# A change to a kernel

A Trainium2 kernel in raw Bass. Each change is traced through the code before it is run; then its result is given, and at the end why.

## The inputs

From the reference program:

~~~python
kernel_name = 'mk_macaron_d1_jaxref_r8_2dbc9f'
~~~

The reference program's inputs, by name, type and shape:

~~~text
L0_attn_q: float32 [2, 512, 512]
L0_attn_w_qkv: float32 [6144, 512]
L0_attn_w_dense: float32 [512, 4096]
L0_ffn_gate_w: float32 [16, 512]
L0_ffn_w_gate_up: float32 [16, 256, 512]
L0_ffn_w_down: float32 [16, 512, 128]
L0_ffn_shared_w_gate_up: float32 [1024, 512]
L0_ffn_shared_w_down: float32 [512, 512]
~~~

## The kernel

This version passes the check below. Parts that the changes do not touch are left out, as marked.

~~~python
from contextlib import ExitStack
from collections import namedtuple
import concourse.bass as bass
from concourse import mybir
F32 = mybir.dt.float32
F32R = mybir.dt.float32r
U32 = mybir.dt.uint32
I32 = mybir.dt.int32
ALU = mybir.AluOpType
ACT = mybir.ActivationFunctionType
AX_X = mybir.AxisListType.X
P = 128
BATCH, SEQ, HID = 2, 512, 512
TOK = BATCH * SEQ
TT = TOK // P
HC = HID // P
NEXP, INTER = 16, 128
NSH = 4
HALF = TT // BATCH
SLOTS = NSH * BATCH
BEFORE = 4
TILES = (2 * TOK + NEXP * (P - 1)) // P
WORDS = TILES // 4 + 1
LOADED_HALF = NEXP // 2 * 16
ROUNDED = 12582912.0
EARLY = (1, 8)
RING = 4
GU = HC * 2 * INTER
FRONT = 2 * INTER
FW = GU + HID
KV, G, D = 8, 4, 128
ST = SEQ // P
SCORE_SCALE = float(D) ** -0.5
MASKED = -1.0e30
EPS = 1e-5
TRI = [P * i * (i + 1) // 2 for i in range(ST + 1)]
COL = [0, 512, 896, 1152]
PARTS = ((0, 0), (0, 1), (1, 0))
def build(nc, x_in, ffn_w, gate_w, wq, wkv, wd, out):
    keep = ExitStack()
    with keep:
        def sb(name, shape, dt, stack=keep):
            return stack.enter_context(nc.sbuf_tensor(name, shape, dt))
        def pair(name, shape, stack=keep):
            return [sb(f"{name}_hi", shape, F32R, stack), sb(f"{name}_lo", shape, F32R, stack)]
        def sem(name):
            return keep.enter_context(nc.semaphore(name))
        def sems(prefix, names):
            return namedtuple("Sems", names)(*[sem(f"{prefix}_{n}") for n in names.split()])
        bank = [keep.enter_context(nc.psum_tensor(f"bank{i}", [P, 512], F32)) for i in range(8)]
        x = sb("x", [P, TT, HID], F32)
        xnT = pair("xnT", [P, HC, TOK])
        ident = sb("ident", [P, P], F32)
        gw_raw = sb("gw_raw", [P, HC, NEXP], F32)
# ... lines 55 to 66 left out
        earlier = sb("earlier", [P, NEXP, NEXP], F32)
# ... lines 68 to 139 left out
        x_rows = nc.dram_tensor("x_rows", [TILES * P, HID], F32).ap()
        y_rows = nc.dram_tensor("y_rows", [TILES * P, HID], F32).ap()
        loaded = sems("loaded", "x0 x1 x2 x3 gate q kv d")
        consts = sems("consts", "mem ident below earlier counts fold zero causal0 causal")
        NORMS = 3
        norm = [sems(f"norm{n}", "var root mul transposed hi lo") for n in range(NORMS)]
# ... lines 146 to 149 left out
        ffn = [sems(f"ffn{n}", "gu_hi gu_lo dn_hi dn_lo g_mm u_mm silu mul act_hi act_lo d_mm added")
               for n in range(2)]
# ... lines 152 to 157 left out
        att = sems("att", "w_hi w_lo proj_mm proj_hi proj_out s_mm masked exp inv normed t_mm t_hi t_lo "
                          "pv_mm pv_hi pv_lo o_mm added")
        stored = sem("stored")
        def wait(eng, s, value):
            if isinstance(value, int) and value <= 0:
                return
            eng.wait_ge(s, value)
        block = keep.enter_context(nc.Block())
        def down_weights(e):
            return wdn_late if e == NSH - 1 else wdn
        def norm_bank(n, t):
            if n == 1:
                return t if t < HALF else 2 * (t % 2)
            return 4 + t % 4
        def copies(n, k, count):
            return 16 * (n * len(range(k, TILES, RING)) + count)
        def places(eng, it, loads=False):
            word = eng.value_load(tile_w[0:1, bass.ds(it, 1)], min_val=0, max_val=NEXP ** (RING + 2) - 1)
            at = [(word >> 4 * k & NEXP - 1) * FW for k in range(RING + 2)]
            if not loads:
                return at, None
            return at, [((word >> 4 * k + 3 & 1) + 1) * LOADED_HALF for k in range(RING + 2)]
        def tile_steps(eng, step, loads=False):
            at, there = places(eng, 0, loads)
            for k in range(4):
                step(0, k, at, there)
            with eng.Fori(1, TILES // 4) as it:
                at, there = places(eng, it, loads)
                for k in range(4):
                    step(it, k, at, there)
            at, there = places(eng, TILES // 4, loads)
            for k in range(TILES % 4 + 1):
                step(TILES // 4, k, at, there)
        def exists(s, first, last):
            return first <= s <= last if isinstance(s, int) else True
        def att_slots(eng, slot):
            for k in range(8):
                slot(0, k)
            with eng.Fori(1, KV - 1) as g:
                for k in range(8):
                    slot(g, k)
            for k in range(8 + 1):
                slot(KV - 1, k)
        def att_tail(slot):
            for k in range(8 + 1, 8 + 5):
                slot(KV - 1, k)
        def o_bank(u):
            return bank[(0, 1, 3, 2)[u - UNITS - 1] if isinstance(u, int) and u > UNITS else 2]
        UNITS = KV * BATCH * G
        PROJ_AHEAD = 4
        QPOS = (0, 1, 3, 5)
        def qpos(u, r, among=QPOS):
            return r if isinstance(u, int) and u >= UNITS - G else among[r]
        XPOS = (None, 2, 4, 6)
        def first_cuts(cut, first=0, last=2 + G):
            flat = "p c d -> p (c d)"
            for n, (w, raw) in enumerate([(wks, raw_kv[:, 0]), (wvs, raw_kv[:, 1])]
                                         + [(wqs[r], raw_q[:, r]) for r in range(G)]):
                if first <= n < last:
                    cut(w[0][:].rearrange(flat), w[1][:].rearrange(flat), raw.rearrange(flat), n + 1)
        def cuts(g, k, cut):
            flat = "p c d -> p (c d)"
            base = 6 + 10 * g
            if k == 4:
                for r in range(G):
                    n = base + 3 + r if exists(8 * g + k, 0, UNITS - 9) else base + 1 + r
                    cut(wds[r][0][:], wds[r][1][:], raw_d[:, r], n)
            if exists(8 * g + k, 0, UNITS - 9):
                if k == 3:
                    cut(wks[0][:].rearrange(flat), wks[1][:].rearrange(flat), raw_kv[:, 0].rearrange(flat), base + 1)
                    cut(wvs[0][:].rearrange(flat), wvs[1][:].rearrange(flat), raw_kv[:, 1].rearrange(flat), base + 2)
                if 4 <= k <= 7:
                    r = k - 4
                    cut(wqs[r][0][:].rearrange(flat), wqs[r][1][:].rearrange(flat), raw_q[:, r].rearrange(flat),
                        base + 7 + r)
        @block.sync
        def _(sp):
            xv = x_in.rearrange("(t p) h -> p t h", p=P)
            for pair_at, s in enumerate((loaded.x0, loaded.x1, loaded.x2, loaded.x3)):
                part = slice(2 * pair_at, 2 * pair_at + 2)
                sp.dma_start(x[:, part, :], xv[:, part, :]).then_inc(s, 16)
            sp.dma_start(gw_raw[:], gate_w).then_inc(loaded.gate, 16)
            def load_shared(n, e):
                f = ffn[n]
                if e >= 2:
                    sp.wait_ge(f.dn_hi, e - 1)
                    sp.wait_ge(f.dn_lo, e - 1)
                sp.dma_start(raw_w[e % 2][:], ffn_w[NEXP + e]).then_inc(raw_loaded[e % 2], 16)
            def load_tile(n, it, k):
                j = 4 * it + k
                wait(sp, moe[n].x_mm, j - RING + 1)
                sp.dma_start(xn[:, k, :], x_rows[bass.ds(j * P, P), :]).then_inc(tile_in[k], 16)
            def store_tile(n, it, k):
                j = 4 * it + k
                sp.wait_ge(moe[n].y_out, j + 1)
                sp.dma_start(y_rows[bass.ds(j * P, P), :], xn[:, RING + k, :]).then_inc(tile_out[k], 16)
            def feed_forward(n):
                if n == 1:
                    sp.wait_ge(att.pv_mm, UNITS)
                for e in range(2):
                    load_shared(n, e)
                if n == 1:
                    sp.wait_ge(att.o_mm, UNITS)
                if n == 0:
                    sp.wait_ge(consts.zero, 1)
                    sp.dma_start(x_rows.rearrange("(j p) h -> p j h", p=P),
                                 experts[:, (NEXP - 1) * FW:(NEXP - 1) * FW + HID].unsqueeze(1).to_broadcast([P, TILES, HID])
                                 ).then_inc(route[n].cleared, 16)
                def load_expert(e):
                    sp.dma_start(experts[:, e * FW:(e + 1) * FW], ffn_w[e]).then_inc(moe[n].weights, 16)
                for e in range(NEXP // 2):
                    if n == 0 and e == 4:
                        load_shared(n, 2)
                    load_expert(e)
                if n == 1:
                    load_shared(n, 2)
                sp.wait_ge(moe[n].weights, LOADED_HALF)
                if n == 0:
                    sp.wait_ge(route[n].cleared, 16)
                for e in range(NEXP // 2, NEXP // 2 + EARLY[n]):
                    load_expert(e)
                sp.wait_ge(route[n].scattered, 2 * TT * 16)
                for k in range(4):
                    load_tile(n, 0, k)
                left = range(NEXP // 2 + EARLY[n], NEXP)
                for e in left[:1]:
                    load_expert(e)
                load_tile(n, 1, 0)
                for e in left[1:3]:
                    load_expert(e)
                load_tile(n, 1, 1)
                for e in left[3:]:
                    load_expert(e)
                for k in range(4):
                    store_tile(n, 0, k)
                    if k < 2:
                        load_tile(n, 1, k + 2)
                with sp.Fori(2, TILES // 4) as it:
                    for k in range(4):
                        load_tile(n, it, k)
                        store_tile(n, it - 1, k)
                last = TILES // 4
                for k in range(4):
                    if k < TILES % 4:
                        load_tile(n, last, k)
                    store_tile(n, last - 1, k)
                for k in range(TILES % 4):
                    if k == TILES % 4 - 2:
                        sp.wait_ge(moe[n].gu_mm, TILES)
                        load_shared(n, 3)
                    store_tile(n, last, k)
            feed_forward(0)
            sp.wait_ge(moe[0].y_mm, TILES)
            sp.dma_start(raw_kv[:], wkv[0]).then_inc(loaded.kv, 16)
            sp.dma_start(raw_q[:], wq[0]).then_inc(loaded.q, 16)
            sp.dma_start(raw_d[:], wd[0]).then_inc(loaded.d, 16)
            with sp.Fori(1, KV) as g:
                wait(sp, att.w_hi, 6 + 10 * (g - 1))
                wait(sp, att.w_lo, 6 + 10 * (g - 1))
                sp.dma_start(raw_kv[:], wkv[bass.ds(g, 1)].rearrange("a p k c d -> (a p) k c d")).then_inc(loaded.kv, 16)
                sp.dma_start(raw_q[:], wq[bass.ds(g, 1)].rearrange("a p r c d -> (a p) r c d")).then_inc(loaded.q, 16)
                wait(sp, att.w_hi, 6 + 10 * (g - 1) + 6)
                wait(sp, att.w_lo, 6 + 10 * (g - 1) + 6)
                sp.dma_start(raw_d[:], wd[bass.ds(g, 1)].rearrange("a p r h -> (a p) r h")).then_inc(loaded.d, 16)
            feed_forward(1)
            for t in range(TT):
                sp.wait_ge(ffn[1].added, HALF * (SLOTS - 2) + t + 1)
                sp.dma_start(out[t * P:(t + 1) * P, :], x[:, t, :]).then_inc(stored, 16)
            sp.wait_ge(stored, TT * 16)
        @block.gpsimd
        def _(pool):
            nc.gpsimd.memset(experts[:, (NEXP - 1) * FW:(NEXP - 1) * FW + HID], 0.0).then_inc(consts.zero, 1)
            nc.gpsimd.memset(ident[:], 0.0).then_inc(consts.mem, 1)
            nc.gpsimd.memset(ones[:], 1.0).then_inc(consts.mem, 1)
            nc.gpsimd.memset(below[:], 1.0).then_inc(consts.mem, 1)
            nc.gpsimd.memset(earlier[:], 1.0).then_inc(consts.mem, 1)
            nc.gpsimd.iota(counts_i[:], pattern=[[1, TILES + 3]], base=0, channel_multiplier=0).then_inc(consts.mem, 1)
            nc.gpsimd.memset(fold[:], 0.0).then_inc(consts.mem, 1)
            pool.wait_ge(consts.mem, 6)
            nc.gpsimd.affine_select(out=ident[:], in_=ident[:], compare_op=ALU.not_equal, fill=1.0, base=0,
                                    pattern=[[-1, P]], channel_multiplier=1).then_inc(consts.ident, 1)
            nc.gpsimd.affine_select(out=below[:], in_=below[:], compare_op=ALU.is_gt, fill=0.0, base=0,
                                    pattern=[[1, P]], channel_multiplier=-1).then_inc(consts.below, 1)
            nc.gpsimd.affine_select(out=earlier[:], in_=earlier[:], compare_op=ALU.is_gt, fill=0.0, base=0,
                                    pattern=[[1, NEXP], [-1, NEXP]], channel_multiplier=0).then_inc(consts.earlier, 1)
            for m in range(2):
                wait(pool, consts.fold, m)
                nc.gpsimd.affine_select(out=fold[:], in_=fold[:], compare_op=ALU.not_equal, fill=1.0, base=-m * NEXP,
                                        pattern=[[-1, NEXP]], channel_multiplier=1).then_inc(consts.fold, 1)
            nc.gpsimd.tensor_copy(counts[:], counts_i[:]).then_inc(consts.counts, 1)
            def low_gu(n, e):
                pool.wait_ge(ffn[n].gu_hi, e + 1)
                nc.gpsimd.tensor_tensor(wgu[1][:].rearrange("p c k i -> p (c k i)"), raw_w[e % 2][:, 0:GU],
                                        wgu[0][:].bitcast(F32).rearrange("p c k i -> p (c k i)"),
                                        ALU.subtract).then_inc(ffn[n].gu_lo, 1)
            def low_dn(n, e):
                pool.wait_ge(ffn[n].dn_hi, e + 1)
                nc.gpsimd.tensor_tensor(wdn[1][:], raw_w[e % 2][:, GU:FW], wdn[0][:].bitcast(F32),
                                        ALU.subtract).then_inc(ffn[n].dn_lo, 1)
            def routed(n):
                base = n * TILES
                def back(par, at, count):
                    pool.wait_ge(tile_part.back_hi, base + count)
                    nc.gpsimd.tensor_tensor(tback[par][1][:], experts[:, bass.ds(at + FRONT, GU - FRONT)],
                                            tback[par][0][:].bitcast(F32),
                                            ALU.subtract).then_inc(tile_part.back_lo, 1)
                def step(it, k, at, there):
                    j, par = 4 * it + k, k % 2
                    if exists(j, 0, TILES - 2):
                        back(1 - par, at[k + 2], j + 2)
                pool.wait_ge(route[n].table, 1)
                back(0, places(pool, 0)[0][1], 1)
                low_dn(n, BEFORE // 2)
                tile_steps(pool, step)
            def feed_forward(n):
                low_gu(n, 0)
                pool.wait_ge(route[n].rows, 1)
                if n == 0:
                    pool.wait_ge(route[n].cleared, 16)
                for t in range(TT):
                    for m in range(2):
                        nc.gpsimd.indirect_dma_start(
                            out=x_rows, out_offset=bass.IndirectOffsetOnAxis(ap=rows[:, t, m:m + 1], axis=0),
                            in_=xn[:, t, :], in_offset=None).then_inc(route[n].scattered, 16)
                routed(n)
                for k in range(RING):
                    pool.wait_ge(tile_out[k], copies(n + 1, k, 0))
                pool.wait_ge(moe[n].y_mm, TILES)
                for t in range(TT):
                    for m in range(2):
                        nc.gpsimd.indirect_dma_start(
                            out=yg[:, t, m, :], out_offset=None, in_=y_rows,
                            in_offset=bass.IndirectOffsetOnAxis(ap=rows[:, t, m:m + 1], axis=0)
                        ).then_inc(gathered[t], 16)
                    if n == 0 and t >= HALF - 1:
                        first_cuts(low_part, t - HALF + 1, t - HALF + 2)
            def slot(g, k):
                u = 8 * g + k
                r = k % 4
                if exists(u, 0, UNITS - 1):
                    for i in (3, 2, 0, 1):
                        if i == 3:
                            wait(pool, att.inv, u + 1)
                        s = sp_[k % 2][:, TRI[i]:TRI[i + 1]]
                        nc.gpsimd.tensor_tensor(s, s, pinv[k % 2][:, i:i + 1].to_broadcast([P, P * (i + 1)]),
                                                ALU.mult).then_inc(att.normed, 1)
                cuts(g, k, low_part)
            def low_part(hi, lo, raw, count):
                wait(pool, att.w_hi, count)
                nc.gpsimd.tensor_tensor(lo, raw, hi.bitcast(F32), ALU.subtract).then_inc(att.w_lo, 1)
            feed_forward(0)
            first_cuts(low_part, HALF + 1)
            nc.gpsimd.memset(causal[:], 0.0).then_inc(consts.causal0, 1)
            pool.wait_ge(consts.causal0, 1)
            nc.gpsimd.affine_select(out=causal[:, 384:512], in_=causal[:, 384:512], compare_op=ALU.is_ge, fill=MASKED,
                                    base=0, pattern=[[-1, P]], channel_multiplier=1).then_inc(consts.causal, 1)
            att_slots(pool, slot)
            feed_forward(1)
        @block.scalar
        def _(act):
            def roots(n, h):
                act.wait_ge(norm[n].var, h + 1)
                part = slice(HALF * h, HALF * h + HALF)
                nc.scalar.activation(root[:, part], rvar[:, part], ACT.Sqrt).then_inc(norm[n].root, 1)
            def turned_norm(n, h):
                for t in range(HALF * h, HALF * h + HALF):
                    act.wait_ge(norm[n].transposed, t + 1)
                    nc.scalar.activation(xnT[0][:, :, t * P:(t + 1) * P],
                                         bank[norm_bank(n, t)][:].rearrange("p (c t) -> p c t", c=HC),
                                         ACT.Copy).then_inc(norm[n].hi, 1)
            def router(n):
                for b in range(BATCH):
                    act.wait_ge(route[n].logits, b + 1)
                    nc.scalar.activation(logT[b], bank[1 + 2 * b][0:2 * NEXP, :],
                                         ACT.Copy).then_inc(route[n].out, 1)
            def weigh(n):
                act.wait_ge(route[n].sub, 1)
                nc.scalar.activation(ratio[:], below_top[:], ACT.Exp).then_inc(route[n].exp, 1)
            def cut_gu(n, e):
                f = ffn[n]
                act.wait_ge(raw_loaded[e % 2], 16 * (n * NSH // 2 + e // 2 + 1))
                wait(act, f.u_mm, 2 * e)
                nc.scalar.activation(wgu[0][:].rearrange("p c k i -> p (c k i)"), raw_w[e % 2][:, 0:GU],
                                     ACT.Copy).then_inc(f.gu_hi, 1)
            def cut_dn(n, e):
                f = ffn[n]
                if e < NSH - 1:
                    wait(act, f.d_mm, 4 * 2 * e)
                nc.scalar.activation(down_weights(e)[0][:], raw_w[e % 2][:, GU:FW], ACT.Copy).then_inc(f.dn_hi, 1)
            def gate(n, s):
                f = ffn[n]
                act.wait_ge(f.g_mm, s + 1)
                wait(act, f.act_lo, s - 1)
                if s == 1:
                    act.wait_ge(route[n].turned, 1)
                nc.scalar.activation(sg[s % 2][:], bank[s % 2][:], ACT.Silu).then_inc(f.silu, 1)
            def high(n, s):
                f = ffn[n]
                act.wait_ge(f.mul, s + 1)
                wait(act, f.d_mm, 4 * (s - 1))
                nc.scalar.activation(ab[s % 2][0][:], sg[s % 2][:], ACT.Copy).then_inc(f.act_hi, 1)
            def shared(n, first, last):
                for s in range(first, last):
                    gate(n, s)
                    if s % 2 and s // 2 + 1 < NSH:
                        cut_gu(n, s // 2 + 1)
                    if s == SLOTS - 3:
                        cut_dn(n, NSH - 1)
                    high(n, s)
                    if s == 2:
                        cut_dn(n, 1)
# ... lines 469 to 471 left out
                def turned(par, count):
                    act.wait_ge(m.x_mm, count)
                    nc.scalar.activation(xT[par][0][:].rearrange("p c t -> p (c t)"), bank[2 + par][:],
                                         ACT.Copy).then_inc(m.x_out, 1)
                def front(at):
                    nc.scalar.activation(tfront[0][:], experts[:, bass.ds(at, FRONT)],
                                         ACT.Copy).then_inc(tile_part.front_hi, 1)
                def back(par, at, there):
                    act.wait_ge(m.weights, there)
                    nc.scalar.activation(tback[par][0][:], experts[:, bass.ds(at + FRONT, GU - FRONT)],
                                         ACT.Copy).then_inc(tile_part.back_hi, 1)
# ... lines 483 to 506 left out
            def high_part(hi, lo, raw, count):
                nc.scalar.activation(hi, raw, ACT.Copy).then_inc(att.w_hi, 1)
            def attention():
                def high_parts(g, k):
                    u = 8 * g + k
                    if k == 3 and exists(u, 0, UNITS - 9):
                        act.wait_ge(loaded.kv, 16 * (g + 2))
                        act.wait_ge(att.proj_mm, PROJ_AHEAD + 7 * (2 * g) + XPOS[2] + 1)
                    if 4 <= k <= 7 and exists(u, 0, UNITS - 9):
                        act.wait_ge(loaded.q, 16 * (g + 2))
                        act.wait_ge(att.proj_mm, PROJ_AHEAD + 7 * (2 * g + (k - 1) // 4) + QPOS[(k - 1) % 4] + 1)
                    if k == 4:
                        act.wait_ge(loaded.d, 16 * (g + 1))
                        wait(act, att.o_mm, u - 4)
                    cuts(g, k, high_part)
                def turned_hi(u, n, lo_col, hi_col, b):
                    act.wait_ge(att.t_mm, 3 * u + n + 1)
                    if n == 0:
                        wait(act, att.pv_mm, u)
                    if n == 2:
                        nc.scalar.activation(pT_last[:], bank[b][:, hi_col - lo_col:hi_col - lo_col + P], ACT.Copy)
                    nc.scalar.activation(pT[0][:, lo_col:hi_col], bank[b][:, 0:hi_col - lo_col],
                                         ACT.Copy).then_inc(att.t_hi, 1)
                def query(src):
                    nc.scalar.activation(q_first[:], src[:, 0:P], ACT.Copy)
                    nc.scalar.activation(qT[0][:, P:], src[:, P:], ACT.Copy).then_inc(att.proj_hi, 1)
                def key(b):
                    nc.scalar.activation(k_first[b][:], bank[0][:, 0:P], ACT.Copy)
                    nc.scalar.activation(kT[b][0][:], bank[0][:], ACT.Copy).then_inc(att.proj_hi, 1)
                def value(b):
                    nc.scalar.activation(v_last[b][:], bank[0][:, 3 * P:], ACT.Copy)
                    nc.scalar.activation(vv[b][0][:, 0:3, :].rearrange("p c d -> p (c d)"), bank[0][:, 0:3 * P],
                                         ACT.Copy).then_inc(att.proj_hi, 1)
# ... lines 540 to 564 left out
                        turned_norm(1, 1)
                    if r in (1, 3) and exists(u, 0, UNITS - 5):
                        act.wait_ge(att.proj_mm, PROJ_AHEAD + 7 * quad + XPOS[r] + 1)
                        if r == 1:
                            key(1 - b)
                        else:
                            value(1 - b)
                    if k < 8:
                        high_parts(g, k)
                turned_norm(1, 0)
                act.wait_ge(att.proj_mm, 1)
                key(0)
                act.wait_ge(att.proj_mm, 3)
                query(bank[4])
                act.wait_ge(att.proj_mm, 4)
                value(0)
                att_slots(act, slot)
            def feed_forward(n):
                roots(2 * n, 0)
                if n == 1:
                    act.wait_ge(att.o_mm, UNITS)
                if n == 0:
                    act.wait_ge(loaded.gate, 16)
                    nc.scalar.activation(gw[:, :, 0, :], gw_raw[:], ACT.Copy).then_inc(route[n].gate_hi, 1)
                cut_gu(n, 0)
                turned_norm(2 * n, 0)
                roots(2 * n, 1)
                cut_dn(n, 0)
                turned_norm(2 * n, 1)
                shared(n, 0, 1)
                router(n)
                shared(n, 1, 2)
                weigh(n)
                shared(n, 2, BEFORE)
                gate(n, BEFORE)
                routed(n)
                high(n, BEFORE)
                shared(n, BEFORE + 1, SLOTS - 2)
                if n == 0:
                    act.wait_ge(loaded.kv, 16)
                    first_cuts(high_part, 0, 2)
                shared(n, SLOTS - 2, SLOTS - 1)
                if n == 0:
                    act.wait_ge(loaded.q, 16)
                    first_cuts(high_part, 2)
                gate(n, SLOTS - 1)
                if n == 0:
                    roots(1, 0)
                high(n, SLOTS - 1)
# ... lines 614 to 617 left out
        def _(dve):
            def statistics(n, h):
# ... lines 620 to 622 left out
                def then(ins):
                    count[0] += 1
                    ins.then_inc(norm_chain, 1)
                    dve.wait_ge(norm_chain, count[0])
                if n == 1:
                    dve.wait_ge(ffn[0].added, HALF * (SLOTS - 1 + h))
                if n == 2:
                    dve.wait_ge(att.added, UNITS - HALF * (1 - h))
                for t in range(HALF * h, HALF * h + HALF):
                    if n == 0 and t % 2 == 0:
                        dve.wait_ge((loaded.x0, loaded.x1, loaded.x2, loaded.x3)[t // 2], 16)
                    nc.vector.bn_stats(stats[:, t, :], x[:, t, :]).then_inc(norm_chain, 1)
                    count[0] += 1
                for t in range(HALF * h, HALF * h + HALF):
                    dve.wait_ge(norm_chain, count[0] - HALF + 1 + t % HALF)
                    nc.vector.bn_aggr(mv[:, t, :], stats[:, t, :]).then_inc(norm_chain, 1)
                count[0] += HALF
                dve.wait_ge(norm_chain, count[0])
                then(nc.vector.tensor_scalar(veps[:, part], mv[:, part, 1], EPS, None, ALU.add))
                nc.vector.reciprocal(rvar[:, part], veps[:, part]).then_inc(s.var, 1)
                return then
            def scaled(n, h, then):
                s = norm[n]
                part = slice(HALF * h, HALF * h + HALF)
                dve.wait_ge(s.root, h + 1)
                then(nc.vector.tensor_tensor(newt[:, part], root[:, part], root[:, part], ALU.mult))
                then(nc.vector.tensor_tensor(newt[:, part], newt[:, part], veps[:, part], ALU.mult))
                then(nc.vector.tensor_scalar(newt[:, part], newt[:, part], -0.5, 1.5, ALU.mult, ALU.add))
                then(nc.vector.tensor_tensor(rstd[:, part], newt[:, part], root[:, part], ALU.mult))
                for t in range(HALF * h, HALF * h + HALF):
                    nc.vector.tensor_scalar(xn[:, t, :], x[:, t, :], mv[:, t, 0:1], rstd[:, t:t + 1], ALU.subtract,
                                            ALU.mult).then_inc(s.mul, 1)
            def normalise(n, h):
                scaled(n, h, statistics(n, h))
            def turned_norm(n, h):
                s = norm[n]
                for t in range(HALF * h, HALF * h + HALF):
                    dve.wait_ge(s.hi, t + 1)
                    nc.vector.tensor_tensor(xnT[1][:, :, t * P:(t + 1) * P],
                                            bank[norm_bank(n, t)][:].rearrange("p (c t) -> p c t", c=HC),
                                            xnT[0][:, :, t * P:(t + 1) * P].bitcast(F32),
                                            ALU.subtract).then_inc(s.lo, 1)
            def router(n):
                s = route[n]
                count = [0]
                def then(ins):
                    count[0] += 1
                    ins.then_inc(s.chain, 1)
                    dve.wait_ge(s.chain, count[0])
                logits = bank[7][:, 0:TT * NEXP].rearrange("p (t e) -> p t e", e=NEXP)
                dve.wait_ge(s.turned, 1)
                then(nc.vector.tensor_copy(scores[:], logits))
                for t in range(TT):
                    last = nc.vector.max(top8[:, t, :], scores[:, t, :])
                then(last)
                for t in range(TT):
                    last = nc.vector.max_index(idx8[:, t, :], top8[:, t, :], scores[:, t, :])
                then(last)
                then(nc.vector.tensor_copy(idxf[:], idx8[:]))
                dve.wait_ge(consts.counts, 1)
                for m in range(2):
                    then(nc.vector.tensor_tensor(hot[:, m], counts[:, 0:NEXP].unsqueeze(1).to_broadcast([P, TT, NEXP]),
                                                 idxf[:, :, m:m + 1].to_broadcast([P, TT, NEXP]), ALU.is_equal))
                nc.vector.tensor_tensor(chosen[:], hot[:, 0], hot[:, 1], ALU.add).then_inc(s.chosen, 1)
                nc.vector.tensor_tensor(below_top[:], top8[:, :, 1], top8[:, :, 0], ALU.subtract).then_inc(s.sub, 1)
                return then
# ... lines 689 to 722 left out
            def low_gu(n, e):
                dve.wait_ge(ffn[n].gu_hi, e + 1)
                nc.vector.tensor_tensor(wgu[1][:].rearrange("p c k i -> p (c k i)"), raw_w[e % 2][:, 0:GU],
                                        wgu[0][:].bitcast(F32).rearrange("p c k i -> p (c k i)"),
                                        ALU.subtract).then_inc(ffn[n].gu_lo, 1)
            def low_dn(n, e):
                dve.wait_ge(ffn[n].dn_hi, e + 1)
                w = down_weights(e)
                nc.vector.tensor_tensor(w[1][:], raw_w[e % 2][:, GU:FW], w[0][:].bitcast(F32),
                                        ALU.subtract).then_inc(ffn[n].dn_lo, 1)
            def add_down(n, s):
                f = ffn[n]
                for t in range(HALF):
                    tile = HALF * (s % 2) + t
                    dve.wait_ge(f.d_mm, HALF * s + t + 1)
                    wait(dve, f.added, HALF * (s - 2) + t + 1)
                    if s >= SLOTS - 2:
                        dve.wait_ge(moe[n].added, 8 * (s % 2) + 4 * (t // 2) + 3 + t % 2)
                    nc.vector.scalar_tensor_tensor(out=x[:, tile, :], in0=bank[4 + t][:], scalar=0.5,
                                                   in1=x[:, tile, :], op0=ALU.mult, op1=ALU.add).then_inc(f.added, 1)
            def multiply(n, s):
                f = ffn[n]
                dve.wait_ge(f.silu, s + 1)
                dve.wait_ge(f.u_mm, s + 1)
                nc.vector.tensor_tensor(sg[s % 2][:], sg[s % 2][:], bank[2 + s % 2][:], ALU.mult).then_inc(f.mul, 1)
            def low(n, s):
                f = ffn[n]
                dve.wait_ge(f.act_hi, s + 1)
                nc.vector.tensor_tensor(ab[s % 2][1][:], sg[s % 2][:], ab[s % 2][0][:].bitcast(F32),
                                        ALU.subtract).then_inc(f.act_lo, 1)
            def shared(n, first, last):
                for s in range(first, last):
                    if s == 1:
                        low_gu(n, 1)
                    multiply(n, s)
                    if s % 2 and s != 1 and s // 2 + 1 < NSH:
                        low_gu(n, s // 2 + 1)
                    low(n, s)
                    if s == SLOTS - 3:
                        low_dn(n, NSH - 1)
                    if s:
                        add_down(n, s - 1)
                    if s == 2:
                        low_dn(n, 1)
# ... lines 767 to 769 left out
                def turned(par, count):
                    dve.wait_ge(m.x_out, count)
                    nc.vector.tensor_tensor(xT[par][1][:].rearrange("p c t -> p (c t)"), bank[2 + par][:],
                                            xT[par][0][:].bitcast(F32).rearrange("p c t -> p (c t)"),
                                            ALU.subtract).then_inc(tile_part.x_lo, 1)
                def front(at, count):
                    dve.wait_ge(tile_part.front_hi, base + count)
                    nc.vector.tensor_tensor(tfront[1][:], experts[:, bass.ds(at, FRONT)],
                                            tfront[0][:].bitcast(F32), ALU.subtract).then_inc(tile_part.front_lo, 1)
# ... lines 779 to 799 left out
            def combine(n, t):
                for m in range(2):
                    for tile in (t, t + 1):
                        if m == 0:
                            dve.wait_ge(gathered[tile], 2 * 16 * (n + 1))
                            dve.wait_ge(ffn[n].added, HALF * (SLOTS - 4) + tile + 1)
                        wait(dve, moe[n].added, 2 * t + 2 * m - 1 + tile - t)
                        nc.vector.scalar_tensor_tensor(out=x[:, tile, :], in0=yg[:, tile, m, :],
                                                       scalar=wtop[:, tile, m:m + 1], in1=x[:, tile, :],
                                                       op0=ALU.mult, op1=ALU.add).then_inc(moe[n].added, 1)
            def attention():
                def turned_lo(u, n, lo_col, hi_col, b):
                    dve.wait_ge(att.t_hi, 3 * u + n + 1)
                    nc.vector.tensor_tensor(pT[1][:, lo_col:hi_col], bank[b][:, 0:hi_col - lo_col],
                                            pT[0][:, lo_col:hi_col].bitcast(F32), ALU.subtract).then_inc(att.t_lo, 1)
                def low(dst, src, hi, s):
                    nc.vector.tensor_tensor(dst, src, hi.bitcast(F32), ALU.subtract).then_inc(s, 1)
                after_statistics = []
                def slot(g, k):
# ... lines 819 to 842 left out
                    if exists(u, 5, UNITS + 4):
                        tile = (3, 4, 5, 6, 7, 0, 1, 2)[k % 8]
                        dve.wait_ge(att.o_mm, u - 4)
                        nc.vector.tensor_tensor(x[:, tile, :], o_bank(u)[:], x[:, tile, :], ALU.add).then_inc(att.added, 1)
                    if exists(u, 1, UNITS):
                        ru, bu = (k - 1) % 4, ((k - 1) // 4) % 2
# ... lines 849 to 854 left out
                    if exists(u, 0, UNITS - 5):
# ... lines 856 to 861 left out
                        if r == 3:
                            dve.wait_ge(att.proj_hi, 3 + 6 * quad + 5 + 1)
                            low(vv[1 - b][1][:, 0:3, :].rearrange("p c d -> p (c d)"), bank[0][:, 0:3 * P],
                                vv[1 - b][0][:, 0:3, :].rearrange("p c d -> p (c d)"), att.proj_out)
                dve.wait_ge(consts.causal, 1)
                dve.wait_ge(att.proj_hi, 1)
                low(kT[0][1][:], bank[0][:], kT[0][0][:], att.proj_out)
                dve.wait_ge(att.proj_mm, 2)
                nc.vector.tensor_copy(vT[:], bank[3][:]).then_inc(att.proj_out, 1)
                dve.wait_ge(att.proj_hi, 2)
                low(qT[1][:, P:], bank[4][:, P:], qT[0][:, P:], att.proj_out)
                dve.wait_ge(att.proj_hi, 3)
                low(vv[0][1][:, 0:3, :].rearrange("p c d -> p (c d)"), bank[0][:, 0:3 * P],
                    vv[0][0][:, 0:3, :].rearrange("p c d -> p (c d)"), att.proj_out)
                att_slots(dve, slot)
                normalise(2, 0)
                att_tail(slot)
            def feed_forward(n):
                if n == 0:
                    normalise(2 * n, 0)
                turned_norm(2 * n, 0)
                if n == 0:
                    dve.wait_ge(route[n].gate_hi, 1)
                    nc.vector.tensor_tensor(gw[:, :, 1, :], gw_raw[:], gw[:, :, 0, :].bitcast(F32),
                                            ALU.subtract).then_inc(route[n].gate_lo, 1)
                normalise(2 * n, 1)
                turned_norm(2 * n, 1)
                low_dn(n, 0)
                shared(n, 0, 1)
                then = router(n)
                place(n, then)
                shared(n, 1, 2)
                tabulate(n, then)
                shared(n, 2, BEFORE)
                multiply(n, BEFORE)
                routed(n)
                low(n, BEFORE)
                shared(n, BEFORE + 1, SLOTS - 1)
                combine(n, 0)
                combine(n, 2)
            feed_forward(0)
            add_down(0, SLOTS - 2)
            then = statistics(1, 0)
            multiply(0, SLOTS - 1)
            scaled(1, 0, then)
            low(0, SLOTS - 1)
            turned_norm(1, 0)
# ... lines 909 to 920 left out
        def _(pe):
            def turn_norm(n, h):
                if n == 0:
                    pe.wait_ge(consts.ident, 1)
                for t in range(HALF * h, HALF * h + HALF):
                    pe.wait_ge(norm[n].mul, t + 1)
                    wait(pe, norm[n].lo, t - 1 if n == 1 and h == 1 else t - 3)
                    for c in range(HC):
                        last = nc.tensor.transpose(bank[norm_bank(n, t)][:, c * P:(c + 1) * P], xn[:, t, c * P:(c + 1) * P],
                                                   ident[:])
                    last.then_inc(norm[n].transposed, 1)
            def router(n):
                if n == 0:
                    pe.wait_ge(route[n].gate_lo, 1)
                    pe.wait_ge(consts.fold, 2)
                for b in range(BATCH):
                    pe.wait_ge(norm[2 * n].lo, HALF * (b + 1))
                    for c in range(HC):
                        nc.tensor.matmul(bank[1 + 2 * b][0:2 * NEXP, :], gw[:, c].rearrange("p a e -> p (a e)"),
                                         xnT[0][:, c, b * SEQ:(b + 1) * SEQ],
                                         start=(c == 0), stop=False, skip_group_check=True)
                        last = nc.tensor.matmul(bank[1 + 2 * b][0:NEXP, :], gw[:, c, 0, :],
                                                xnT[1][:, c, b * SEQ:(b + 1) * SEQ],
                                                start=False, stop=(c == HC - 1), skip_group_check=True)
                    last.then_inc(route[n].logits, 1)
                for t in range(TT):
                    if t % HALF == 0:
                        pe.wait_ge(route[n].out, t // HALF + 1)
                    last = nc.tensor.matmul(bank[7][:, t * NEXP:(t + 1) * NEXP],
                                            logT[t // HALF][:, t % HALF * P:(t % HALF + 1) * P], fold[:],
                                            start=True, stop=True)
                last.then_inc(route[n].turned, 1)
            def gate_up(n, s):
                f, tb, par = ffn[n], s % 2, s % 2
                pe.wait_ge(f.gu_lo, s // 2 + 1)
                pe.wait_ge(norm[2 * n].lo, HALF * (tb + 1))
                wait(pe, f.mul, s - 1)
                for half, done in ((0, f.g_mm), (1, f.u_mm)):
                    if half == 1 and s == 2:
                        pe.wait_ge(route[n].rows, 1)
                    m = 0
                    for c in range(HC):
                        if half == 1 and s == 1 and c == 2:
                            rank(n)
                        for a, b in PARTS:
                            last = nc.tensor.matmul(bank[2 * half + par][:], wgu[a][:, c, half, :],
                                                    xnT[b][:, c, tb * SEQ:(tb + 1) * SEQ],
                                                    start=(m == 0), stop=(m == 3 * HC - 1))
                            m += 1
                    last.then_inc(done, 1)
            def down(n, s, tiles=range(HALF)):
                f = ffn[n]
                w = down_weights(s // 2)
                pe.wait_ge(f.dn_lo, s // 2 + 1)
                pe.wait_ge(f.act_lo, s + 1)
                for t in tiles:
                    wait(pe, f.added, HALF * (s - 1) + t + 1)
                    if s == 0 and t == 3:
                        pe.wait_ge(route[n].chosen, 1)
# ... lines 980 to 983 left out
            def rank(n):
                pe.wait_ge(route[n].chosen, 1)
                pe.wait_ge(consts.earlier, 1)
                pe.wait_ge(ffn[n].mul, 1)
                flat = chosen[:].rearrange("p t e -> p (t e)")
                nc.tensor.matmul(bank[2][:, 0:TT * NEXP], below[:], flat, start=True, stop=False,
                                 skip_group_check=True)
                for t in range(TT):
                    last = nc.tensor.matmul(bank[2][:, (t + 1) * NEXP:(TT + 1) * NEXP], ones[:],
                                            chosen[:, t, :].unsqueeze(1).to_broadcast([P, TT - t, NEXP]),
                                            start=False, stop=(t == TT - 1), skip_group_check=True)
                last.then_inc(route[n].ranked, 1)
            def turn(n, k, it, par, count):
                pe.wait_ge(tile_in[k], copies(n, k, it + 1))
                wait(pe, tile_part.x_lo, n * TILES + count - 2)
                for c in range(HC):
                    last = nc.tensor.transpose(bank[2 + par][:, c * P:(c + 1) * P], xn[:, k, c * P:(c + 1) * P],
                                               ident[:])
                last.then_inc(moe[n].x_mm, 1)
            def routed(n):
                m = moe[n]
                base = n * TILES
                def turn_hidden(j, par):
                    pe.wait_ge(m.mul, j)
                    if isinstance(j, int) and j <= 2:
                        pe.wait_ge(ffn[n].added, HALF * (BEFORE - 1) + j)
                    wait(pe, m.h_out, j - 1)
                    nc.tensor.transpose(bank[4 + 1 - par][:, 0:P], ht[:], ident[:]).then_inc(m.h_mm, 1)
                def step(it, k, at, there):
                    j, par = 4 * it + k, k % 2
# ... lines 1014 to 1044 left out
            def attention():
                def project(w, b, before, into=bank[0]):
                    wait(pe, att.proj_out, before)
                    m = 0
                    for c in range(HC):
                        for a, z in PARTS:
                            last = nc.tensor.matmul(into[:], w[a][:, c, :], xnT[z][:, c, b * SEQ:(b + 1) * SEQ],
                                                    start=(m == 0), stop=(m == 3 * HC - 1))
                            m += 1
                    last.then_inc(att.proj_mm, 1)
                def turn_value(before):
                    wait(pe, att.proj_out, before)
                    for j in range(ST):
                        last = nc.tensor.transpose(bank[0][:, j * P:(j + 1) * P], vT[:, j * P:(j + 1) * P], ident[:])
                    last.then_inc(att.proj_mm, 1)
                def turn(par, j, b, at):
                    for i in range(j, ST):
                        last = nc.tensor.transpose(bank[b][:, at + (i - j) * P:at + (i - j + 1) * P],
                                                   sp_[par][:, TRI[i] + j * P:TRI[i] + (j + 1) * P], ident[:])
                    return last
                def slot(g, k):
# ... lines 1066 to 1099 left out
                    if exists(u, 5, UNITS + 4):
                        ob = (0, 1, 1, 1, 1, 0, 0, 0)[k % 8]
                        tile = (r - 1) % 4
                        if r == 1:
                            pe.wait_ge(att.pv_lo, u - 1)
                        wait(pe, att.added, UNITS - HALF if isinstance(u, int) and u > UNITS else u - 5)
                        m = 0
                        for h in range(G):
                            if k == 5:
                                pe.wait_ge(att.w_lo, 6 + 10 * g + (3 if exists(u, 0, UNITS - 9) else 1) + h)
                            for a, z in PARTS:
                                last = nc.tensor.matmul(o_bank(u)[:], oT[ob][h][a][:, tile * P:(tile + 1) * P],
# ... lines 1112 to 1130 left out
                    if isinstance(u, int) and u == 1:
                        pe.wait_ge(att.proj_out, before + QPOS[1] + 1)
                        turn_norm(1, 1)
                        pe.wait_ge(norm[1].lo, TT)
                    if r and exists(u, 0, UNITS - 5):
                        at = before + XPOS[r]
                        if r == 1:
                            if k == 5:
                                pe.wait_ge(att.w_lo, 6 + 10 * g + 2)
                            project(wks, 1 - b, at)
                        if r == 2:
                            project(wvs, 1 - b, at)
                        if r == 3:
                            turn_value(at)
                pe.wait_ge(norm[1].lo, HALF)
                pe.wait_ge(att.w_lo, 1)
                project(wks, 0, 0)
                pe.wait_ge(att.w_lo, 2)
                project(wvs, 0, 0, bank[3])
                pe.wait_ge(att.w_lo, 3)
                pe.wait_ge(ffn[0].added, HALF * SLOTS)
                project(wqs[0], 0, 0, bank[4])
                turn_value(2)
                att_slots(pe, slot)
                att_tail(slot)
            def feed_forward(n):
                turn_norm(2 * n, 0)
                gate_up(n, 0)
                turn_norm(2 * n, 1)
                router(n)
                gate_up(n, 1)
                down(n, 0)
                for s in range(2, BEFORE):
                    gate_up(n, s)
                    down(n, s - 1)
                gate_up(n, BEFORE)
                pe.wait_ge(route[n].table, 1)
                down(n, BEFORE - 1, range(0, HALF // 2))
                pe.wait_ge(ffn[n].mul, BEFORE + 1)
                turn(n, 0, 0, 0, 1)
                down(n, BEFORE - 1, range(HALF // 2, HALF))
                routed(n)
                gate_up(n, BEFORE + 1)
                pe.wait_ge(moe[n].y_out, TILES)
                down(n, BEFORE)
                gate_up(n, BEFORE + 2)
                down(n, BEFORE + 1)
                if n == 0:
                    down(n, SLOTS - 2)
                    gate_up(n, SLOTS - 1)
                    turn_norm(1, 0)
                else:
                    gate_up(n, SLOTS - 1)
                    down(n, SLOTS - 2)
                down(n, SLOTS - 1)
            feed_forward(0)
            attention()
            feed_forward(1)
def _layout(np, q, w_qkv, w_dense, gate, w_gate_up, w_down, sh_gate_up, sh_down):
    gu = w_gate_up.reshape(NEXP, 2, INTER, HC, P).transpose(0, 4, 3, 1, 2).reshape(NEXP, P, GU)
    sgu = sh_gate_up.reshape(2, NSH, INTER, HC, P).transpose(1, 4, 3, 0, 2).reshape(NSH, P, GU)
    dn = w_down.transpose(0, 2, 1)
    sdn = sh_down.reshape(HID, NSH, INTER).transpose(1, 2, 0)
    ffn_w = np.concatenate([np.concatenate([gu, dn], 2), np.concatenate([sgu, sdn], 2)], 0)
    gate_w = gate.reshape(NEXP, HC, P).transpose(2, 1, 0)
    nq = KV * G * D
    wq = w_qkv[:nq].reshape(KV, G, D, HC, P).transpose(0, 4, 1, 3, 2)
    wkv = w_qkv[nq:].reshape(2, KV, D, HC, P).transpose(1, 4, 0, 3, 2)
    wd = w_dense.reshape(HID, KV, G, D).transpose(1, 3, 2, 0)
    return dict(x=q.reshape(TOK, HID), ffn_w=ffn_w, gate_w=gate_w, wq=wq, wkv=wkv, wd=wd)
def kernel(**inputs):
# ... lines 1202 to 1209 left out
    for name, v in laid.items():
        arrays[f"in_{name}"] = np.ascontiguousarray(v)
        args.append(nc.dram_tensor(f"in_{name}", v.shape, mybir.dt.from_np(v.dtype), kind="ExternalInput").ap())
    out = nc.dram_tensor("out_x", (TOK, HID), F32, kind="ExternalOutput").ap()
# ... lines 1214 to 1217 left out
~~~

## The check

Each version is built for the chip and then run in the instruction-level simulator with its race detector on. The run must end, and the outputs must be finite and agree with the reference within bounds. A version can fail by a data race, a semaphore race, a deadlock, NaN or inf, wrong values, a read of memory that it has not written, or a refusal by the build. The simulator fills memory that was never written with NaN and refuses most reads of bytes that still belong to an earlier tile. The race detector takes semaphore waits and drains, with what follows from them, as order. Queue order serves between TensorE's matmuls and transposes, except in the row-tile case below; on another engine it does not order a compute instruction's write after an earlier compute instruction's read, whatever the distance. It also counts as data races, when nothing orders them, two engines on one PSUM bank and 32-partition quadrant, reads included; two matmuls from different row tiles of one tiling mode into one bank and quadrant; and two Pool instructions in which different Q7 cores both read or both write the same 16 partitions, the cores being counted from each operand's start partition. A wait on an engine's compute instruction covers its earlier compute instructions. Most reads of SBUF or PSUM bytes last written under another tensor's name are refused, padding included.

## Change 1, to the kernel above

~~~diff
--- before.py
+++ after.py
@@ -233,10 +233,10 @@
         @block.sync
         def _(sp):
             xv = x_in.rearrange("(t p) h -> p t h", p=P)
-            for pair_at, s in enumerate((loaded.x0, loaded.x1, loaded.x2, loaded.x3)):
+            def load_x(pair_at):
+                s = (loaded.x0, loaded.x1, loaded.x2, loaded.x3)[pair_at]
                 part = slice(2 * pair_at, 2 * pair_at + 2)
                 sp.dma_start(x[:, part, :], xv[:, part, :]).then_inc(s, 16)
-            sp.dma_start(gw_raw[:], gate_w).then_inc(loaded.gate, 16)
             def load_shared(n, e):
                 f = ffn[n]
                 if e >= 2:
@@ -254,8 +254,15 @@
             def feed_forward(n):
                 if n == 1:
                     sp.wait_ge(att.pv_mm, UNITS)
-                for e in range(2):
-                    load_shared(n, e)
+                if n == 0:
+                    load_x(0)
+                    load_x(1)
+                load_shared(n, 0)
+                if n == 0:
+                    load_x(2)
+                    load_x(3)
+                    sp.dma_start(gw_raw[:], gate_w).then_inc(loaded.gate, 16)
+                load_shared(n, 1)
                 if n == 1:
                     sp.wait_ge(att.o_mm, UNITS)
                 if n == 0:
@@ -370,7 +377,8 @@
                 low_dn(n, BEFORE // 2)
                 tile_steps(pool, step)
             def feed_forward(n):
-                low_gu(n, 0)
+                if n == 1:
+                    low_gu(n, 0)
                 pool.wait_ge(route[n].rows, 1)
                 if n == 0:
                     pool.wait_ge(route[n].cleared, 16)
@@ -583,11 +591,11 @@
                 roots(2 * n, 0)
                 if n == 1:
                     act.wait_ge(att.o_mm, UNITS)
+                cut_gu(n, 0)
+                turned_norm(2 * n, 0)
                 if n == 0:
                     act.wait_ge(loaded.gate, 16)
                     nc.scalar.activation(gw[:, :, 0, :], gw_raw[:], ACT.Copy).then_inc(route[n].gate_hi, 1)
-                cut_gu(n, 0)
-                turned_norm(2 * n, 0)
                 roots(2 * n, 1)
                 cut_dn(n, 0)
                 turned_norm(2 * n, 1)
@@ -881,10 +889,12 @@
                     normalise(2 * n, 0)
                 turned_norm(2 * n, 0)
                 if n == 0:
+                    low_gu(n, 0)
+                normalise(2 * n, 1)
+                if n == 0:
                     dve.wait_ge(route[n].gate_hi, 1)
                     nc.vector.tensor_tensor(gw[:, :, 1, :], gw_raw[:], gw[:, :, 0, :].bitcast(F32),
                                             ALU.subtract).then_inc(route[n].gate_lo, 1)
-                normalise(2 * n, 1)
                 turned_norm(2 * n, 1)
                 low_dn(n, 0)
                 shared(n, 0, 1)
@@ -950,6 +960,22 @@
                                             logT[t // HALF][:, t % HALF * P:(t % HALF + 1) * P], fold[:],
                                             start=True, stop=True)
                 last.then_inc(route[n].turned, 1)
+            def first_gate_up(n):
+                f = ffn[n]
+                for m, (a, b) in enumerate(PARTS):
+                    if m == 0:
+                        pe.wait_ge(f.gu_hi, 1)
+                        pe.wait_ge(norm[2 * n].hi, HALF)
+                    elif m == 1:
+                        pe.wait_ge(norm[2 * n].lo, HALF)
+                    else:
+                        pe.wait_ge(f.gu_lo, 1)
+                    for half, done in ((0, f.g_mm), (1, f.u_mm)):
+                        for c in range(HC):
+                            last = nc.tensor.matmul(bank[2 * half][:], wgu[a][:, c, half, :], xnT[b][:, c, 0:SEQ],
+                                                    start=(m == 0 and c == 0), stop=(m == 2 and c == HC - 1))
+                        if m == 2:
+                            last.then_inc(done, 1)
             def gate_up(n, s):
                 f, tb, par = ffn[n], s % 2, s % 2
                 pe.wait_ge(f.gu_lo, s // 2 + 1)
@@ -1153,9 +1179,17 @@
                 turn_value(2)
                 att_slots(pe, slot)
                 att_tail(slot)
+            def keep_busy(count):
+                for _ in range(count):
+                    nc.tensor.transpose(bank[0][:, 0:P], ident[:], ident[:])
             def feed_forward(n):
+                if n == 0:
+                    pe.wait_ge(consts.ident, 1)
+                    keep_busy(36)
                 turn_norm(2 * n, 0)
-                gate_up(n, 0)
+                if n == 0:
+                    keep_busy(8)
+                first_gate_up(n)
                 turn_norm(2 * n, 1)
                 router(n)
                 gate_up(n, 1)
~~~

### Trace

1. The hunks in order.
 - SP: the four x loads and the gate load move into `feed_forward`, split around `load_shared(n, 0)`. Semaphores loaded.x0..x3, loaded.gate and raw_loaded.
 - Pool: `low_gu(n, 0)` runs only for n == 1. It touches wgu[1], raw_w[0] and gu_lo.
 - ACT: `cut_gu` and `turned_norm(2n, 0)` now come before the gate copy. They touch wgu[0], xnT[0] and gw.
 - DVE: for n == 0, `low_gu(0, 0)` is added after `turned_norm(0, 0)`, and the gw low part moves after `normalise(0, 1)`.
 - PE: new `first_gate_up(n)` on banks 0 and 2, with waits on gu_hi, norm.hi, norm.lo and gu_lo.
 - PE: `keep_busy` writes bank[0][:, 0:128]. `first_gate_up(n)` replaces `gate_up(n, 0)` for both n = 0 and n = 1.

2. SP. For n = 0 the issue order is x0, x1, raw_w[0], x2, x3, gate, raw_w[1]. Each x load has its own semaphore, waited by DVE with `(loaded.x0, ...)[t // 2], 16`. None of these DMAs is preceded by a wait, since e = 0 and 1 skip the `e >= 2` branch. For n = 1 the order is the same as before. Nothing can block here.

3. Pool and DVE, low_gu. For n = 0, gu_lo of ffn[0] gets its first increment from DVE, after `dve.wait_ge(ffn[n].gu_hi, e + 1)`. The second also comes from DVE, at s == 1 in `shared`. Does the reload of raw_w[0] (e = 2) still follow the read? SP waits `f.dn_lo, e - 1` = 1, from DVE's `low_dn(0, 0)`, which stands after `low_gu(0, 0)` on DVE, and a wait on an engine's compute instruction covers its earlier compute instructions. For n = 1 the reader is Pool: PE waits `f.gu_lo, 1` inside `first_gate_up` before `turn_norm(2, 1)`, ACT's hi copies of tiles 4..7 follow those transposes, and DVE's lo and `low_dn` follow them. Ordered.

4. ACT and DVE for n = 0, a possible cycle. DVE: statistics(0,0), var 1, root 1 from ACT, mul 1..4, then hi 1..4. ACT: roots(0,0), cut_gu (raw_loaded[0] at 16), hi 1..4 from transposed, gate copy (loaded.gate), roots(0,1). DVE: lo 1..4, low_gu, then normalise(0,1), which gives var 2 and takes root 2. ACT reaches `roots(n, 1)` after the gate copy, which depends only on a DMA. DVE's gw low part waits gate_hi, already issued before root 2. PE's router waits gate_lo later. No cycle closes. The norm_chain counts lie only in statistics and `then`, and keep their order.

5. `keep_busy(36)` for n = 0. It reads ident after `consts.ident, 1`. Does anything else hold bank 0? `norm_bank(0, t)` is 4 + t % 4, and the first ACT read of bank 0 is gate(0, 0) after g_mm 1. The 44 transposes and the first real matmul are TensorE on full tiles, so queue order serves. The output is fp32 from fp32 and 128 columns wide, like the passing transposes. Bits left set by them are cleared by the `start=(m == 0 and c == 0)` matmul, as the Trainium skill's PSUM page says of `first_mm` over the whole bank.

6. `first_gate_up` arithmetic. m = 0 uses (0,0), four chunks into bank 0, then four into bank 2. m = 1 uses (0,1), and m = 2 uses (1,0). Each bank gets 12 matmuls, one start and one stop. The groups are in separate banks, so neither clears the other's bits. g_mm and u_mm get one increment each, at m == 2. The operands: xnT[0] columns 0:512 after hi 4, xnT[1] after lo 4, wgu[0] after gu_hi 1, wgu[1] after gu_lo 1. The values for n = 0 come out as before.

7. The removed wait. `gate_up(n, 0)` waited gu_lo 1 and norm[2n].lo 4 before its first write to banks 0 and 2. Now the first write waits only gu_hi 1 and norm[2n].hi 4, both ACT semaphores. For n = 0 no earlier user exists. For n = 1, who used banks 0 and 2 last?

8. The end of attention. UNITS = 8 * 2 * 4 = 64. `o_bank(u)` for u = 65, 66, 67, 68 gives banks 0, 1, 3, 2. DVE reads them in slot: `dve.wait_ge(att.o_mm, u - 4)`, then `tensor_tensor(x[:, tile, :], o_bank(u)[:], ...)` with att.added. Those four are in `att_tail(slot)`, k = 9..12, and DVE's order is `att_slots`, `normalise(2, 0)`, `att_tail(slot)`, then feed_forward(1) with `turned_norm(2, 0)`. So the read of bank 0 (added 61) and of bank 2 (added 64) come after norm[2].mul 1..4 and before norm[2].lo 1.

9. Does PE have another wait that covers added 61..64? In its tail PE waits `UNITS - HALF` = 60 for u > UNITS. Then `turn_norm(2, 0)` waits norm[2].mul 1..4, which precede the tail on DVE, and `norm[n].lo, t - 3`, which is 0 or less for t = 0..3. Then `first_gate_up(1)` waits gu_hi 1 and norm[2].hi 4.

10. Does ACT carry DVE's tail to PE? ACT in feed_forward(1): `roots(2, 0)` waits norm[2].var 1, before the tail. `att.o_mm, UNITS` is a PE semaphore. `cut_gu(1, 0)` waits raw_loaded[0], a DMA issued after `att.pv_mm, UNITS`. `turned_norm(2, 0)` waits transposed 1..4 from PE. None of these follows added 61..64. Part of slot is left out for PE, ACT and DVE, but the printed waits leave no edge: PE's tail is deliberately held only to 60, because DVE runs `normalise(2, 0)` first.

11. Timing sketch: after mul 4 DVE has four PSUM adds of 512 fp32 elements in a row, with bank 2 last. Meanwhile PE does four transposes, ACT one copy, and PE can start on bank 0 and then bank 2. The bank 2 read is likely still pending or running when PE's start matmul overwrites it. That is a write over unread output-projection sums and a two-engine access to one bank. The old code closed it, as lo 4 is a later DVE instruction than the tail.

12. The remaining accesses for n = 1: xnT[0] is written by the same ACT copies as before, and wgu[1] by Pool under gu_lo. These hold. `turn_norm(2, 1)` comes after m = 1's lo 4 wait, so banks 4..7 are safe.

13. Weighing: the n = 0 pass looks sound, with no cycle and right sums. At n = 1 the PE writes to banks 0 and 2 at m = 0 are not ordered after the DVE tail reads of those banks. Wrong values might follow too, but the missing order is there on every schedule and should be reported first. The forecast is a data race on PSUM between TensorE and VectorE at the start of the second feed-forward.

Verdict before the run: it fails with a data race (chance of passing: 4 in 100).

### Result

The version failed with a data race.

~~~text
PsumBankConflict: PSUM bank conflict (core 0): PE WRITE(bank0) and the earlier DVE READ(bank0) both use PSUM bank 0, partitions 0-31, and nothing orders them: the earlier instruction is DVE instruction #1543 and engine PE is only synchronized with DVE instructions through #1542.
Prior Instruction I-4755 : DVE TensorTensor wait:S[att_o_mm]>=61 out=[dt.float32@x_set+2048:[[4096, 128], [1, 512]]] in=[dt.float32@bank0_set:[[512, 128], [1, 512]], dt.float32@x_set+2048:[[4096, 128], [1, 512]]] op=AluOpType.add  update:S[att_added]++1
Current Instruction I-8461 :  PE Matmult wait:S[norm2_hi]>=4 out=[dt.float32@bank0_set:[[512, 128], [1, 512]]] in=[dt.float32r@xnT_hi_set:[[4096, 128], [1, 512]], dt.float32r@wgu_hi_set:[[1024, 128], [1, 128]]] start_tensor_calc=True stop_tensor_calc=False tile_size=(128, 128) tile_position=(0, 0) 
~~~

## Trying a fix

Step 9 found it: the PE matmul waiting norm2_hi >= 4 meets DVE #1543, the bank 0 read that waited att_o_mm >= 61, while PE is synchronized only through #1542. Step 8's bank 2 read needs order too, so PE must wait for att.added 64.

~~~diff
--- before.py
+++ after.py
@@ -965,4 +965,6 @@
                 for m, (a, b) in enumerate(PARTS):
                     if m == 0:
+                        if n == 1:
+                            pe.wait_ge(att.added, UNITS)
                         pe.wait_ge(f.gu_hi, 1)
                         pe.wait_ge(norm[2 * n].hi, HALF)
~~~

att.added reaches 64 at the last tail add, so the wait orders both bank 0 and bank 2 reads before PE's first write. No cycle: the tail needs o_mm at most 64, issued earlier by PE, and normalise(2, 0) needs added 60 and ACT's root. The guard spares n = 0, where the count would never arrive. Left-out lines could still hide a second fault, but the printed order of wgu, raw_w and gate copies holds. Chance of passing: 90 in 100.

The patched version passed the check.

The run confirms that the wait on `att.added` orders both tail reads before PE's first write; the patched version was not run on a chip. The patch cures the fault. Bank 0 needs only 61, so waiting for 64 there gives up a possible overlap of its first four matmuls with the last three tail adds. The moved loads and copies passed with the rest, but no run tested those hunks alone.

## Why change 1 failed

The deciding rule, in the check and in the Trainium skill's PSUM page, is that two engines on one bank and quadrant need an order. Before the change, `gate_up(1, 0)` waited `norm[2].lo` 4, which DVE issues after its tail, so that wait covered the PSUM reads. By that page a chip raises `PSUM_COLLISION` and may return wrong data when they overlap. The start matmul could also overwrite unread sums (not run).

The trace in hindsight. The forecast was right, and by the real cause. Steps 7 to 10 decided it.

Step 7 is false in "For n = 0 no earlier user exists": the 44 `keep_busy` transposes write bank 0 first, as step 5 says; they are TensorE work too, so nothing changes. Step 6's "come out as before" is too strong: the sums now run part by part instead of chunk by chunk, so the same products are added in another order and the last bits may differ.

Step 11's "likely still pending or running" is a timing guess, not run. Step 10 leaned on left-out parts of slot; the message settles that doubt for bank 0. Step 4's chain counts lie partly in left-out statistics.

To carry over. When a first matmul is moved ahead of a wait on another engine's later step, list the last reads and writes of its PSUM banks by other engines. Check which remaining wait, directly or through another engine, covers each of them, separately for every call of the shared function.
